# A change to a kernel

A Trainium2 kernel in raw Bass. Each change is traced through the code before it is run; then its result is given, and at the end why.

## The kernel

This version passes the check below.

~~~python
from contextlib import ExitStack
import concourse.bass as bass
from concourse import mybir
ALU = mybir.AluOpType
ACT = mybir.ActivationFunctionType
F32 = mybir.dt.float32
I32 = mybir.dt.int32
P = 128
DMA = 16
def dlrm_tower(nc, dense_ctx, ids, tables, W1, b1, W2, b2, W3, out):
    batch, F = ids.shape
    D = tables[0].shape[1]
    ND = dense_ctx.shape[1]
    H1, H2 = W1.shape[1], W2.shape[1]
    TILES = batch // P
    UT = 2
    UNITS = TILES // UT
    UB = UT * P
    GROUP = 4
    QP = P // GROUP
    PAIRS = F * (F - 1) // 2
    K1 = -(-(PAIRS + ND) // P)
    C1, C2 = H1 // P, H2 // P
    BANK = 512
    assert D == P and F <= QP and PAIRS + ND == W1.shape[0] and TILES % UT == 0
    TG = [(f, min(f + 4, F)) for f in range(0, F, 4)]
    NT = len(TG)
    T_DVE, T_ACT = (NT + 1) // 2, NT // 2
    SG = 8
    NS = P // GROUP // SG
    segments = []
    row = 0
    for i in range(F - 1):
        j = i + 1
        while j < F:
            n = min(F - j, P - row % P)
            segments.append((i, j, n, row // P, row % P))
            row, j = row + n, j + n
    dense_row = (row // P, row % P)
    assert row == PAIRS and row % P + ND <= P
    ZD = DMA * (len(segments) + 1)
    M_STEPS = C1 + C2 + 1
    with ExitStack() as ctx:
        def sb(name, shape, dt=F32):
            return ctx.enter_context(nc.sbuf_tensor(name, shape, dt))
        def sem(name):
            return ctx.enter_context(nc.semaphore(name))
        ids_sb = sb("ids_sb", [P, TILES, F], I32)
        idx = sb("idx", [P, UT, F], I32)
        dense_sb = sb("dense_sb", [P, TILES, ND])
        denseT = sb("denseT", [ND, TILES, P])
        W1_sb = sb("W1_sb", [P, K1, H1])
        W2_sb = sb("W2_sb", [P, C1, H2])
        W3_sb = sb("W3_sb", [P, C2])
        b1_sb = sb("b1_sb", [P, C1])
        b2_sb = sb("b2_sb", [P, C2])
        ident = sb("ident", [P, P])
        E = [sb(f"E{u}", [P, F, D]) for u in range(UT)]
        ET = [sb(f"ET{u}", [P, P, QP]) for u in range(UT)]
        Gs = [sb(f"Gs{u}", [F, F, P]) for u in range(UT)]
        Z = sb("Z", [P, K1, UB])
        h1 = sb("h1", [P, C1, UB])
        h2 = sb("h2", [P, C2, UB])
        y_sb = sb("y_sb", [1, P, TILES])
        psT = [ctx.enter_context(nc.psum_tensor(f"psT{n}", [P, 4, P], F32)) for n in range(2)]
        psG = [ctx.enter_context(nc.psum_tensor(f"psG{n}", [P, 2, BANK], F32)) for n in range(2)]
        psM = [ctx.enter_context(nc.psum_tensor(f"psM{n}", [P, BANK], F32)) for n in range(2)]
        ids_landed = sem("ids_landed")
        dense_landed = sem("dense_landed")
        weights_landed = sem("weights_landed")
        cleared = sem("cleared")
        ident_ready = sem("ident_ready")
        idx_ready = sem("idx_ready")
        gathered = [[sem(f"gathered{u}_{q}") for q in range(NT)] for u in range(UT)]
        dense_t_done = sem("dense_t_done")
        dense_ready = sem("dense_ready")
        t_done = sem("t_done")
        et_dve = sem("et_dve")
        et_act = sem("et_act")
        g_done = sem("g_done")
        gs_dve = sem("gs_dve")
        gs_act = sem("gs_act")
        z_landed = [sem(f"z_landed{u}") for u in range(UT)]
        m_done = sem("m_done")
        relu_done = sem("relu_done")
        y_ready = sem("y_ready")
        out_landed = sem("out_landed")
        block = ctx.enter_context(nc.Block())
        dense_banks = [psT[0], psT[1], psM[0], psM[1]]
        DG = TILES // 4
        @block.sync
        def _(sp):
            sp.dma_start(ids_sb[:], ids.rearrange("(p t) f -> p t f", t=TILES)).then_inc(ids_landed, DMA)
            sp.dma_start(dense_sb[:], dense_ctx.rearrange("(p t) f -> p t f", t=TILES)).then_inc(dense_landed, DMA)
            for c in range(K1):
                n = min(P, W1.shape[0] - c * P)
                sp.dma_start(W1_sb[0:n, c, :], W1[c * P:c * P + n, :]).then_inc(weights_landed, DMA)
            sp.dma_start(W2_sb[:], W2.rearrange("(c p) n -> p c n", p=P)).then_inc(weights_landed, DMA)
            with nc.allow_non_contiguous_dma("vectors, once"):
                sp.dma_start(W3_sb[:], W3.rearrange("(c p) n -> p (c n)", p=P)).then_inc(weights_landed, DMA)
                sp.dma_start(b1_sb[:], b1.rearrange("(c p) -> p c", p=P)).then_inc(weights_landed, DMA)
                sp.dma_start(b2_sb[:], b2.rearrange("(c p) -> p c", p=P)).then_inc(weights_landed, DMA)
            sp.wait_ge(dense_ready, DG)
            def scatter_tile(i, u, first):
                t = UT * i + u
                sp.wait_ge(gs_dve, NS * t + NS)
                sp.wait_ge(gs_act, NS * t + NS)
                if not first:
                    sp.wait_ge(m_done, M_STEPS * (i - 1) + C1)
                for fi, j, n, c, r in segments:
                    sp.dma_start(Z[r:r + n, c, u * P:(u + 1) * P], Gs[u][fi:fi + 1, j:j + n, :])\
                      .then_inc(z_landed[u], DMA)
                c, r = dense_row
                sp.dma_start(Z[r:r + ND, c, u * P:(u + 1) * P], denseT[:, bass.ts(t, 1), :])\
                  .then_inc(z_landed[u], DMA)
            for u in range(UT):
                scatter_tile(0, u, True)
            with sp.Fori(1, UNITS) as i:
                for u in range(UT):
                    scatter_tile(i, u, False)
            sp.wait_ge(y_ready, UNITS)
            sp.dma_start(out.rearrange("b o -> o b"), y_sb[:, :, :].rearrange("o p t -> o (p t)"))\
              .then_inc(out_landed, DMA)
            sp.wait_ge(out_landed, DMA)
        @block.gpsimd
        def _(pool):
            pool.memset(ident[:], 0.0).then_inc(cleared, 1)
            for u in range(UT):
                pool.memset(ET[u][:, :, F:], 0.0).then_inc(cleared, 1)
            pool.wait_ge(cleared, 1 + UT)
            pool.affine_select(out=ident[:], in_=ident[:], compare_op=ALU.not_equal, fill=1.0, base=0,
                               pattern=[[-1, P]], channel_multiplier=1).then_inc(ident_ready, 1)
            def gather_tile(i, u, first):
                t = UT * i + u
                pool.wait_ge(idx_ready, t + 1)
                for q, (f0, f1) in enumerate(TG):
                    if not first:
                        pool.wait_ge(t_done, NT * (t - UT) + q + 1)
                        pool.reg_add(turns, turns, 1)
                    for f in range(f0, f1):
                        pool.indirect_dma_start(
                            E[u][:, f, :], None, tables[f],
                            bass.IndirectOffsetOnAxis(ap=idx[:, u, f:f + 1], axis=0),
                        ).then_inc(gathered[u][q], DMA)
            turns = pool.alloc_register("turns")
            pool.reg_mov(turns, 0)
            for u in range(UT):
                gather_tile(0, u, True)
            with pool.Fori(1, UNITS) as i:
                for u in range(UT):
                    gather_tile(i, u, False)
        @block.tensor
        def _(pe):
            pe.wait_ge(ident_ready, 1)
            pe.wait_ge(dense_landed, DMA)
            for g in range(DG):
                for k in range(4):
                    last = pe.transpose(dense_banks[g][0:ND, k * P:(k + 1) * P] if g >= 2 else
                                        dense_banks[g][0:ND, k, :], dense_sb[:, 4 * g + k, :], ident[:])
                last.then_inc(dense_t_done, 1)
            def transposes(i, u):
                t = UT * i + u
                for q, (f0, f1) in enumerate(TG):
                    pe.wait_ge(gathered[u][q], DMA * (f1 - f0) * (i + 1))
                    if q >= 2:
                        if q % 2:
                            pe.wait_ge(et_act, T_ACT * t + (q - 1) // 2)
                        else:
                            pe.wait_ge(et_dve, T_DVE * t + q // 2)
                    elif not (isinstance(t, int) and t == 0):
                        pe.wait_ge(et_dve if q else et_act, (T_DVE if q else T_ACT) * t)
                    else:
                        pe.wait_ge(dense_ready, DG)
                    for f in range(f0, f1):
                        last = pe.transpose(psT[(u + q) % 2][:, f - f0, :], E[u][:, f, :], ident[:])
                    last.then_inc(t_done, 1)
            def dot_products(i, u, first):
                t = UT * i + u
                pe.wait_ge(et_dve, T_DVE * t + T_DVE)
                pe.wait_ge(et_act, T_ACT * t + T_ACT)
                for s in range(NS):
                    if not (first and s < 2):
                        pe.wait_ge(gs_dve, NS * t + s - 1)
                        pe.wait_ge(gs_act, NS * t + s - 1)
                    for m in range(SG):
                        b = GROUP * (s * SG + m)
                        stationary = ET[u][:, b:b + GROUP, :].rearrange("d b f -> d (b f)")
                        moving = ET[u][:, b:b + GROUP, 0:F]
                        half = SG // 2
                        last = pe.matmul(psG[s % 2][:, m // half, (m % half) * GROUP * F:(m % half + 1) * GROUP * F],
                                         stationary, moving, start=True, stop=True)
                    last.then_inc(g_done, 1)
            def mlp(i, first):
                for u in range(UT):
                    pe.wait_ge(z_landed[u], ZD * i + ZD)
                if first:
                    pe.wait_ge(weights_landed, DMA * (K1 + 4))
                for m in range(C1):
                    if m == 0:
                        if not first:
                            pe.wait_ge(y_ready, i)
                            pe.wait_ge(relu_done, (C1 + C2) * i)
                    elif m >= 2:
                        pe.wait_ge(relu_done, (C1 + C2) * i + m - 1)
                    for c in range(K1):
                        n = min(P, W1.shape[0] - c * P)
                        last = pe.matmul(psM[m % 2][:, 0:UB], W1_sb[0:n, c, m * P:(m + 1) * P], Z[0:n, c, :],
                                         start=(c == 0), stop=(c == K1 - 1))
                    last.then_inc(m_done, 1)
                pe.wait_ge(relu_done, (C1 + C2) * i + C1)
                for m in range(C2):
                    for c in range(C1):
                        last = pe.matmul(psM[(C1 + m) % 2][:, 0:UB], W2_sb[:, c, m * P:(m + 1) * P], h1[:, c, :],
                                         start=(c == 0), stop=(c == C1 - 1))
                    last.then_inc(m_done, 1)
                pe.wait_ge(relu_done, (C1 + C2) * i + C1 + C2)
                for c in range(C2):
                    last = pe.matmul(psM[0][0:1, 0:UB], W3_sb[:, c:c + 1], h2[:, c, :],
                                     start=(c == 0), stop=(c == C2 - 1))
                last.then_inc(m_done, 1)
            transposes(0, 0)
            transposes(0, 1)
            dot_products(0, 0, True)
            with pe.Fori(1, UNITS) as i:
                transposes(i, 0)
                dot_products(i - 1, 1, False)
                transposes(i, 1)
                dot_products(i, 0, False)
                mlp_unit = i - 1
                mlp(mlp_unit, False)
            dot_products(UNITS - 1, 1, False)
            mlp(UNITS - 1, False)
        def copy_et(eng, copy, i, u, q, first, done):
            t = UT * i + u
            f0, f1 = TG[q]
            eng.wait_ge(t_done, NT * t + q + 1)
            if not first:
                eng.wait_ge(g_done, NS * (t - UT) + NS)
            dst = ET[u][:, :, f0:f1].rearrange("d p f -> d f p")
            copy(dst, psT[(u + q) % 2][:, 0:f1 - f0, :]).then_inc(done, 1)
        def copy_gs(eng, copy, i, u, quarters, first, done):
            t = UT * i + u
            if not first:
                eng.wait_ge(z_landed[u], ZD * i)
            for s in range(NS):
                eng.wait_ge(g_done, NS * t + s + 1)
                for g in quarters:
                    src = psG[s % 2][QP * g:QP * g + F, :, 0:SG // 2 * GROUP * F]\
                        .rearrange("i h (n c) -> i h n c", c=GROUP * F)[:, :, :, g * F:(g + 1) * F]
                    dst = Gs[u][:, :, s * SG * GROUP:(s + 1) * SG * GROUP]\
                        .rearrange("i j (h n c) -> i h n j c", h=2, c=GROUP)[:, :, :, :, g]
                    last = copy(dst, src)
                last.then_inc(done, 1)
        @block.vector
        def _(dve):
            dve.wait_ge(ids_landed, DMA)
            for u in range(UT):
                dve.tensor_copy(idx[:, u, :], ids_sb[:, u, :]).then_inc(idx_ready, 1)
            for g in range(2):
                dve.wait_ge(dense_t_done, g + 1)
                dve.tensor_copy(denseT[:, 4 * g:4 * g + 4, :], psT[g][0:ND, :, :]).then_inc(dense_ready, 1)
            dve.wait_ge(cleared, 1 + UT)
            def tile_in(i, u, first):
                for q in range(0, NT, 2):
                    copy_et(dve, dve.tensor_copy, i, u, q, first, et_dve)
            def next_indices(i, u):
                dve.tensor_copy(idx[:, u:u + 1, :], ids_sb[:, bass.ts(UT * (i + 1) + u, 1), :]).then_inc(idx_ready, 1)
            def write_y(i, first):
                dve.wait_ge(m_done, M_STEPS * i + M_STEPS)
                dve.tensor_copy(y_sb[:, :, bass.ds(UT * i, UT)].rearrange("o p t -> o t p"),
                                psM[0][0:1, 0:UB].rearrange("o (t p) -> o t p", t=UT)).then_inc(y_ready, 1)
            tile_in(0, 0, True)
            next_indices(0, 0)
            tile_in(0, 1, True)
            next_indices(0, 1)
            copy_gs(dve, dve.tensor_copy, 0, 0, (0, 1), True, gs_dve)
            with dve.Fori(1, UNITS - 1) as i:
                tile_in(i, 0, False)
                next_indices(i, 0)
                copy_gs(dve, dve.tensor_copy, i - 1, 1, (0, 1), False, gs_dve)
                tile_in(i, 1, False)
                next_indices(i, 1)
                copy_gs(dve, dve.tensor_copy, i, 0, (0, 1), False, gs_dve)
                write_y(i - 1, False)
            i = UNITS - 1
            tile_in(i, 0, False)
            copy_gs(dve, dve.tensor_copy, i - 1, 1, (0, 1), False, gs_dve)
            tile_in(i, 1, False)
            copy_gs(dve, dve.tensor_copy, i, 0, (0, 1), False, gs_dve)
            write_y(i - 1, False)
            copy_gs(dve, dve.tensor_copy, i, 1, (0, 1), False, gs_dve)
            write_y(i, False)
        @block.scalar
        def _(act):
            for g in range(2, DG):
                act.wait_ge(dense_t_done, g + 1)
                act.copy(denseT[:, 4 * g:4 * g + 4, :],
                         dense_banks[g][0:ND, :].rearrange("d (t p) -> d t p", t=4)).then_inc(dense_ready, 1)
            act.wait_ge(weights_landed, DMA * (K1 + 4))
            def tile_in(i, u, first):
                for q in range(1, NT, 2):
                    copy_et(act, act.copy, i, u, q, first, et_act)
            def relus(i):
                for m in range(C1):
                    act.wait_ge(m_done, M_STEPS * i + m + 1)
                    act.activation(h1[:, m, :], psM[m % 2][:, 0:UB], ACT.Relu, bias=b1_sb[:, m:m + 1])\
                       .then_inc(relu_done, 1)
                for m in range(C2):
                    act.wait_ge(m_done, M_STEPS * i + C1 + m + 1)
                    act.activation(h2[:, m, :], psM[(C1 + m) % 2][:, 0:UB], ACT.Relu, bias=b2_sb[:, m:m + 1])\
                       .then_inc(relu_done, 1)
            tile_in(0, 0, True)
            tile_in(0, 1, True)
            copy_gs(act, act.copy, 0, 0, (2, 3), True, gs_act)
            with act.Fori(1, UNITS) as i:
                tile_in(i, 0, False)
                copy_gs(act, act.copy, i - 1, 1, (2, 3), False, gs_act)
                tile_in(i, 1, False)
                copy_gs(act, act.copy, i, 0, (2, 3), False, gs_act)
                relus(i - 1)
            copy_gs(act, act.copy, UNITS - 1, 1, (2, 3), False, gs_act)
            relus(UNITS - 1)
def kernel(**inputs):
    import numpy as np
    import concourse.bacc as bacc
    from concourse.bass_utils import run_bass_kernel_spmd
    nc = bacc.Bacc("TRN2", target_bir_lowering=False, num_devices=1)
    arrays, aps = {}, {}
    for name, value in inputs.items():
        arrays[f"in_{name}"] = np.ascontiguousarray(value)
        a = arrays[f"in_{name}"]
        aps[name] = nc.dram_tensor(f"in_{name}", a.shape, mybir.dt.from_np(a.dtype), kind="ExternalInput").ap()
    batch, features = inputs["ids"].shape
    out = nc.dram_tensor("y_out", (batch, 1), F32, kind="ExternalOutput").ap()
    dlrm_tower(nc, aps["dense_ctx"], aps["ids"], [aps[f"tbl_{f}"] for f in range(features)],
               aps["W_top1"], aps["b_top1"], aps["W_top2"], aps["b_top2"], aps["W_top3"], out)
    result = run_bass_kernel_spmd(nc, [arrays], core_ids=[0])
    return result.results[0]["y_out"]
~~~

## The check

Each version is built for the chip and then run in the instruction-level simulator with its race detector on. The run must end, and the outputs must be finite and agree with the reference within bounds. A version can fail by a data race, a semaphore race, a deadlock, NaN or inf, wrong values, a read of memory that it has not written, or a refusal by the build. The simulator fills memory that was never written with NaN and refuses most reads of bytes that still belong to an earlier tile.

## Change 1, to the kernel above

~~~diff
--- before.py
+++ after.py
@@ -4,9 +4,21 @@
 ALU = mybir.AluOpType
 ACT = mybir.ActivationFunctionType
 F32 = mybir.dt.float32
+F32R = mybir.dt.float32r
 I32 = mybir.dt.int32
 P = 128
 DMA = 16
+SPLIT_ROWS = 125
+ONEHOT = (4, 12, 16, 19, 22, 24, 25, 26)
+GATHERED = ((0, 1, 4), (5, 1, 4), (9, 1, 3), (13, 1, 3), (17, 3, 3), (18, 3, 2))
+def spread(few, many):
+    steps, taken = [], 0
+    for n, step in enumerate(few):
+        steps.append(step)
+        upto = len(many) * (n + 1) // len(few)
+        steps += many[taken:upto]
+        taken = upto
+    return steps
 def dlrm_tower(nc, dense_ctx, ids, tables, W1, b1, W2, b2, W3, out):
     batch, F = ids.shape
     D = tables[0].shape[1]
@@ -21,13 +33,24 @@
     PAIRS = F * (F - 1) // 2
     K1 = -(-(PAIRS + ND) // P)
     C1, C2 = H1 // P, H2 // P
-    BANK = 512
     assert D == P and F <= QP and PAIRS + ND == W1.shape[0] and TILES % UT == 0
-    TG = [(f, min(f + 4, F)) for f in range(0, F, 4)]
+    TG = [[f0 + step * n for n in range(count)] for f0, step, count in GATHERED]
     NT = len(TG)
-    T_DVE, T_ACT = (NT + 1) // 2, NT // 2
-    SG = 8
+    TH = NT // 2
+    assert NT % 2 == 0 and sorted(sum(TG, []) + list(ONEHOT)) == list(range(F))
+    slot_of = {f: n for n, f in enumerate(sum(TG, []))}
+    NF = len(slot_of)
+    NO = len(ONEHOT)
+    VR = SPLIT_ROWS
+    chunks = [tables[f].shape[0] // VR for f in ONEHOT]
+    first_chunk = [sum(chunks[:n]) for n in range(NO)]
+    CMAX = max(chunks)
+    kinds = sorted(set(chunks))
+    RP = NO // 2
+    assert all(tables[f].shape[0] % VR == 0 for f in ONEHOT) and NO % 4 == 0
+    SG = 4
     NS = P // GROUP // SG
+    VQ, AQ = (0,), (1, 2, 3)
     segments = []
     row = 0
     for i in range(F - 1):
@@ -39,44 +62,85 @@
     dense_row = (row // P, row % P)
     assert row == PAIRS and row % P + ND <= P
     ZD = DMA * (len(segments) + 1)
-    M_STEPS = C1 + C2 + 1
+    MS = C1 + C2 + 1
+    RELUS = C1 + C2
+    WEIGHT_DMAS = K1 + 4
+    g_steps = [("G", s) for s in range(NS)]
+    o_steps = [("O", k) for k in range(NO)]
+    t_steps = [("T", q) for q in range(NT)]
+    m_steps = [("M", m) for m in range(MS)]
+    PHASE_A = spread(t_steps, g_steps + o_steps)
+    PHASE_B = spread(t_steps, [g_steps[0]] + [step for n in range(MS) for step in (m_steps[n], g_steps[n + 1])])
+    assert MS + 1 == NS
     with ExitStack() as ctx:
         def sb(name, shape, dt=F32):
             return ctx.enter_context(nc.sbuf_tensor(name, shape, dt))
+        def bank(name):
+            return ctx.enter_context(nc.psum_tensor(name, [P, 4, P], F32))
         def sem(name):
             return ctx.enter_context(nc.semaphore(name))
         ids_sb = sb("ids_sb", [P, TILES, F], I32)
         idx = sb("idx", [P, UT, F], I32)
-        dense_sb = sb("dense_sb", [P, TILES, ND])
-        denseT = sb("denseT", [ND, TILES, P])
+        rows = sb("rows", [P, TILES, QP + ND])
+        idsT = sb("idsT", [F, TILES, P], F32R)
+        wide = sb("wide", [P, TILES * P])
+        denseT = wide[0:ND, :].rearrange("d (t p) -> d t p", t=TILES)
+        y_sb = wide[QP:QP + 1, :].rearrange("o (p t) -> o p t", t=TILES)
         W1_sb = sb("W1_sb", [P, K1, H1])
         W2_sb = sb("W2_sb", [P, C1, H2])
         W3_sb = sb("W3_sb", [P, C2])
         b1_sb = sb("b1_sb", [P, C1])
         b2_sb = sb("b2_sb", [P, C2])
         ident = sb("ident", [P, P])
-        E = [sb(f"E{u}", [P, F, D]) for u in range(UT)]
-        ET = [sb(f"ET{u}", [P, P, QP]) for u in range(UT)]
-        Gs = [sb(f"Gs{u}", [F, F, P]) for u in range(UT)]
+        select = sb("select", [F, NO, VR], F32R)
+        number = [sb(f"number{c}", [VR, c], I32) for c in kinds]
+        numberf = [sb(f"numberf{c}", [VR, c]) for c in kinds]
+        high = sb("high", [VR, sum(chunks), D], F32R)
+        low = sb("low", [VR, sum(chunks), D], F32R)
+        index = sb("index", [VR, 2, 2, UB])
+        onehot = [sb(f"onehot{n}", [VR, CMAX, UB], F32R) for n in range(2)]
+        E = [sb(f"E{u}", [P, NF, D]) for u in range(UT)]
+        ET = sb("ET", [P, UT, P, QP])
+        Gs_all = sb("Gs_all", [P, F, P])
+        Gs = [Gs_all[P // UT * u:P // UT * u + F, :, :] for u in range(UT)]
+        raw = [Gs_all[0:VR, n * F // 2:n * F // 2 + CMAX, :] for n in range(2)]
         Z = sb("Z", [P, K1, UB])
         h1 = sb("h1", [P, C1, UB])
         h2 = sb("h2", [P, C2, UB])
-        y_sb = sb("y_sb", [1, P, TILES])
-        psT = [ctx.enter_context(nc.psum_tensor(f"psT{n}", [P, 4, P], F32)) for n in range(2)]
-        psG = [ctx.enter_context(nc.psum_tensor(f"psG{n}", [P, 2, BANK], F32)) for n in range(2)]
-        psM = [ctx.enter_context(nc.psum_tensor(f"psM{n}", [P, BANK], F32)) for n in range(2)]
+        psT = [bank(f"psT{n}") for n in range(2)]
+        psG = [bank(f"psG{n}") for n in range(2)]
+        psM = bank("psM")
+        psR = bank("psR")
+        psO = [bank(f"psO{n}") for n in range(2)]
+        def flat(b):
+            return b[:, :, :].rearrange("p a b -> p (a b)")
+        def half(b, n):
+            return flat(b)[:, n * UB:(n + 1) * UB]
         ids_landed = sem("ids_landed")
         dense_landed = sem("dense_landed")
         weights_landed = sem("weights_landed")
         cleared = sem("cleared")
         ident_ready = sem("ident_ready")
+        numbers_made = sem("numbers_made")
+        rows_ready = sem("rows_ready")
+        select_ready = sem("select_ready")
+        raw_landed = [sem(f"raw_landed{n}") for n in range(2)]
+        high_ready = sem("high_ready")
+        low_ready = sem("low_ready")
         idx_ready = sem("idx_ready")
         gathered = [[sem(f"gathered{u}_{q}") for q in range(NT)] for u in range(UT)]
-        dense_t_done = sem("dense_t_done")
-        dense_ready = sem("dense_ready")
+        slot_free = sem("slot_free")
+        rows_t_done = sem("rows_t_done")
+        rows_t_dve = sem("rows_t_dve")
+        rows_t_act = sem("rows_t_act")
         t_done = sem("t_done")
         et_dve = sem("et_dve")
         et_act = sem("et_act")
+        r_done = sem("r_done")
+        index_ready = sem("index_ready")
+        onehot_ready = sem("onehot_ready")
+        o_done = sem("o_done")
+        o_copied = sem("o_copied")
         g_done = sem("g_done")
         gs_dve = sem("gs_dve")
         gs_act = sem("gs_act")
@@ -86,27 +150,42 @@
         y_ready = sem("y_ready")
         out_landed = sem("out_landed")
         block = ctx.enter_context(nc.Block())
-        dense_banks = [psT[0], psT[1], psM[0], psM[1]]
-        DG = TILES // 4
+        def wait_since(eng, semaphore, count):
+            if not (isinstance(count, int) and count <= 0):
+                eng.wait_ge(semaphore, count)
+        row_banks = [psT[0], psT[1], psG[0], psG[1]]
+        RG = TILES // 4
+        assert RG == len(row_banks)
+        def weight_rows(c):
+            return min(P, W1.shape[0] - c * P)
         @block.sync
         def _(sp):
             sp.dma_start(ids_sb[:], ids.rearrange("(p t) f -> p t f", t=TILES)).then_inc(ids_landed, DMA)
-            sp.dma_start(dense_sb[:], dense_ctx.rearrange("(p t) f -> p t f", t=TILES)).then_inc(dense_landed, DMA)
+            def load_table(k):
+                c = chunks[k]
+                sp.dma_start(raw[k % 2][:, 0:c, :], tables[ONEHOT[k]].rearrange("(p c) d -> p c d", c=c))\
+                  .then_inc(raw_landed[k % 2], DMA)
+            load_table(0)
+            sp.dma_start(rows[:, :, QP:], dense_ctx.rearrange("(p t) f -> p t f", t=TILES)).then_inc(dense_landed, DMA)
+            load_table(1)
+            for k in range(2, NO):
+                sp.wait_ge(low_ready, k - 1)
+                load_table(k)
             for c in range(K1):
-                n = min(P, W1.shape[0] - c * P)
+                n = weight_rows(c)
                 sp.dma_start(W1_sb[0:n, c, :], W1[c * P:c * P + n, :]).then_inc(weights_landed, DMA)
             sp.dma_start(W2_sb[:], W2.rearrange("(c p) n -> p c n", p=P)).then_inc(weights_landed, DMA)
             with nc.allow_non_contiguous_dma("vectors, once"):
                 sp.dma_start(W3_sb[:], W3.rearrange("(c p) n -> p (c n)", p=P)).then_inc(weights_landed, DMA)
                 sp.dma_start(b1_sb[:], b1.rearrange("(c p) -> p c", p=P)).then_inc(weights_landed, DMA)
                 sp.dma_start(b2_sb[:], b2.rearrange("(c p) -> p c", p=P)).then_inc(weights_landed, DMA)
-            sp.wait_ge(dense_ready, DG)
+            sp.wait_ge(rows_t_act, RG)
             def scatter_tile(i, u, first):
                 t = UT * i + u
                 sp.wait_ge(gs_dve, NS * t + NS)
                 sp.wait_ge(gs_act, NS * t + NS)
                 if not first:
-                    sp.wait_ge(m_done, M_STEPS * (i - 1) + C1)
+                    sp.wait_ge(m_done, MS * (i - 1) + C1)
                 for fi, j, n, c, r in segments:
                     sp.dma_start(Z[r:r + n, c, u * P:(u + 1) * P], Gs[u][fi:fi + 1, j:j + n, :])\
                       .then_inc(z_landed[u], DMA)
@@ -119,31 +198,29 @@
                 for u in range(UT):
                     scatter_tile(i, u, False)
             sp.wait_ge(y_ready, UNITS)
-            sp.dma_start(out.rearrange("b o -> o b"), y_sb[:, :, :].rearrange("o p t -> o (p t)"))\
-              .then_inc(out_landed, DMA)
+            sp.dma_start(out.rearrange("b o -> o b"), y_sb.rearrange("o p t -> o (p t)")).then_inc(out_landed, DMA)
             sp.wait_ge(out_landed, DMA)
         @block.gpsimd
         def _(pool):
-            pool.memset(ident[:], 0.0).then_inc(cleared, 1)
-            for u in range(UT):
-                pool.memset(ET[u][:, :, F:], 0.0).then_inc(cleared, 1)
-            pool.wait_ge(cleared, 1 + UT)
-            pool.affine_select(out=ident[:], in_=ident[:], compare_op=ALU.not_equal, fill=1.0, base=0,
-                               pattern=[[-1, P]], channel_multiplier=1).then_inc(ident_ready, 1)
             def gather_tile(i, u, first):
                 t = UT * i + u
                 pool.wait_ge(idx_ready, t + 1)
-                for q, (f0, f1) in enumerate(TG):
+                pool.sem_inc(slot_free, 1)
+                for q, group in enumerate(TG):
                     if not first:
                         pool.wait_ge(t_done, NT * (t - UT) + q + 1)
-                        pool.reg_add(turns, turns, 1)
-                    for f in range(f0, f1):
+                        pool.sem_inc(slot_free, 1)
+                    for f in group:
                         pool.indirect_dma_start(
-                            E[u][:, f, :], None, tables[f],
+                            E[u][:, slot_of[f], :], None, tables[f],
                             bass.IndirectOffsetOnAxis(ap=idx[:, u, f:f + 1], axis=0),
                         ).then_inc(gathered[u][q], DMA)
-            turns = pool.alloc_register("turns")
-            pool.reg_mov(turns, 0)
+            pool.memset(ident[:], 0.0).then_inc(cleared, 1)
+            pool.wait_ge(cleared, 1)
+            pool.affine_select(out=ident[:], in_=ident[:], compare_op=ALU.not_equal, fill=1.0, base=0,
+                               pattern=[[-1, P]], channel_multiplier=1).then_inc(ident_ready, 1)
+            for n, c in enumerate(kinds):
+                pool.iota(number[n][:], pattern=[[1, c]], base=0, channel_multiplier=c).then_inc(numbers_made, 1)
             for u in range(UT):
                 gather_tile(0, u, True)
             with pool.Fori(1, UNITS) as i:
@@ -152,174 +229,272 @@
         @block.tensor
         def _(pe):
             pe.wait_ge(ident_ready, 1)
+            pe.wait_ge(rows_ready, 1)
             pe.wait_ge(dense_landed, DMA)
-            for g in range(DG):
-                for k in range(4):
-                    last = pe.transpose(dense_banks[g][0:ND, k * P:(k + 1) * P] if g >= 2 else
-                                        dense_banks[g][0:ND, k, :], dense_sb[:, 4 * g + k, :], ident[:])
-                last.then_inc(dense_t_done, 1)
-            def transposes(i, u):
+            for g in range(RG):
+                for n in range(4):
+                    last = pe.transpose(row_banks[g][0:QP + ND, n, :], rows[:, 4 * g + n, :], ident[:])
+                last.then_inc(rows_t_done, 1)
+            def T(i, u, q, first):
                 t = UT * i + u
-                for q, (f0, f1) in enumerate(TG):
-                    pe.wait_ge(gathered[u][q], DMA * (f1 - f0) * (i + 1))
-                    if q >= 2:
-                        if q % 2:
-                            pe.wait_ge(et_act, T_ACT * t + (q - 1) // 2)
-                        else:
-                            pe.wait_ge(et_dve, T_DVE * t + q // 2)
-                    elif not (isinstance(t, int) and t == 0):
-                        pe.wait_ge(et_dve if q else et_act, (T_DVE if q else T_ACT) * t)
-                    else:
-                        pe.wait_ge(dense_ready, DG)
-                    for f in range(f0, f1):
-                        last = pe.transpose(psT[(u + q) % 2][:, f - f0, :], E[u][:, f, :], ident[:])
-                    last.then_inc(t_done, 1)
-            def dot_products(i, u, first):
+                pe.wait_ge(gathered[u][q], DMA * len(TG[q]) * (i + 1))
+                if q >= 2 or not first:
+                    pe.wait_ge(et_act if q % 2 else et_dve, TH * t + q // 2)
+                else:
+                    pe.wait_ge(rows_t_dve, RG)
+                    pe.wait_ge(rows_t_act, RG)
+                for n, f in enumerate(TG[q]):
+                    last = pe.transpose(psT[q % 2][:, n, :], E[u][:, slot_of[f], :], ident[:])
+                last.then_inc(t_done, 1)
+            def R(i, r):
+                for n in range(2):
+                    last = pe.matmul(half(psR, n)[0:VR, :], select[:, 2 * r + n, :], idsT[:, bass.ts(i, UT), :],
+                                     start=True, stop=True)
+                last.then_inc(r_done, 1)
+            def O(i, k, first, last_unit):
+                n = NO * i + k
+                pe.wait_ge(onehot_ready, n + 1)
+                if not (first and k < 2):
+                    pe.wait_ge(o_copied, n - 1)
+                r = k // 2 + 2
+                indices_follow = k % 2 and (r < RP or not last_unit)
+                if indices_follow:
+                    pe.wait_ge(index_ready, RP * i + k // 2 + 2)
+                for c in range(chunks[k]):
+                    for part in (high, low):
+                        last = pe.matmul(half(psO[k % 2], 0), part[:, first_chunk[k] + c, :], onehot[k % 2][:, c, :],
+                                         start=(c == 0 and part is high), stop=(c == chunks[k] - 1 and part is low))
+                last.then_inc(o_done, 1)
+                if indices_follow:
+                    R(i + r // RP, r % RP)
+            def G(i, u, s, first):
                 t = UT * i + u
-                pe.wait_ge(et_dve, T_DVE * t + T_DVE)
-                pe.wait_ge(et_act, T_ACT * t + T_ACT)
-                for s in range(NS):
-                    if not (first and s < 2):
-                        pe.wait_ge(gs_dve, NS * t + s - 1)
-                        pe.wait_ge(gs_act, NS * t + s - 1)
-                    for m in range(SG):
-                        b = GROUP * (s * SG + m)
-                        stationary = ET[u][:, b:b + GROUP, :].rearrange("d b f -> d (b f)")
-                        moving = ET[u][:, b:b + GROUP, 0:F]
-                        half = SG // 2
-                        last = pe.matmul(psG[s % 2][:, m // half, (m % half) * GROUP * F:(m % half + 1) * GROUP * F],
-                                         stationary, moving, start=True, stop=True)
-                    last.then_inc(g_done, 1)
-            def mlp(i, first):
-                for u in range(UT):
-                    pe.wait_ge(z_landed[u], ZD * i + ZD)
-                if first:
-                    pe.wait_ge(weights_landed, DMA * (K1 + 4))
-                for m in range(C1):
-                    if m == 0:
-                        if not first:
-                            pe.wait_ge(y_ready, i)
-                            pe.wait_ge(relu_done, (C1 + C2) * i)
-                    elif m >= 2:
-                        pe.wait_ge(relu_done, (C1 + C2) * i + m - 1)
+                if s == 0:
+                    pe.wait_ge(et_dve, TH * t + TH)
+                    pe.wait_ge(et_act, TH * t + TH)
+                    pe.wait_ge(o_copied, NO * i + NO)
+                if not (first and s < 2):
+                    pe.wait_ge(gs_dve, NS * t + s - 1)
+                    pe.wait_ge(gs_act, NS * t + s - 1)
+                for m in range(SG):
+                    b = GROUP * (s * SG + m)
+                    stationary = ET[:, u, b:b + GROUP, :].rearrange("d b f -> d (b f)")
+                    moving = ET[:, u, b:b + GROUP, 0:F]
+                    last = pe.matmul(flat(psG[s % 2])[:, m * GROUP * F:(m + 1) * GROUP * F],
+                                     stationary, moving, start=True, stop=True)
+                last.then_inc(g_done, 1)
+            def M(i, m):
+                if m == 0:
+                    for u in range(UT):
+                        pe.wait_ge(z_landed[u], ZD * i + ZD)
+                    wait_since(pe, y_ready, i)
+                else:
+                    pe.wait_ge(relu_done, RELUS * i + m)
+                if m < C1:
                     for c in range(K1):
-                        n = min(P, W1.shape[0] - c * P)
-                        last = pe.matmul(psM[m % 2][:, 0:UB], W1_sb[0:n, c, m * P:(m + 1) * P], Z[0:n, c, :],
+                        n = weight_rows(c)
+                        last = pe.matmul(half(psM, 0), W1_sb[0:n, c, m * P:(m + 1) * P], Z[0:n, c, :],
                                          start=(c == 0), stop=(c == K1 - 1))
-                    last.then_inc(m_done, 1)
-                pe.wait_ge(relu_done, (C1 + C2) * i + C1)
-                for m in range(C2):
+                elif m < C1 + C2:
                     for c in range(C1):
-                        last = pe.matmul(psM[(C1 + m) % 2][:, 0:UB], W2_sb[:, c, m * P:(m + 1) * P], h1[:, c, :],
+                        last = pe.matmul(half(psM, 0), W2_sb[:, c, (m - C1) * P:(m - C1 + 1) * P], h1[:, c, :],
                                          start=(c == 0), stop=(c == C1 - 1))
-                    last.then_inc(m_done, 1)
-                pe.wait_ge(relu_done, (C1 + C2) * i + C1 + C2)
-                for c in range(C2):
-                    last = pe.matmul(psM[0][0:1, 0:UB], W3_sb[:, c:c + 1], h2[:, c, :],
-                                     start=(c == 0), stop=(c == C2 - 1))
+                else:
+                    for c in range(C2):
+                        last = pe.matmul(half(psM, 0)[0:1, :], W3_sb[:, c:c + 1], h2[:, c, :],
+                                         start=(c == 0), stop=(c == C2 - 1))
                 last.then_inc(m_done, 1)
-            transposes(0, 0)
-            transposes(0, 1)
-            dot_products(0, 0, True)
-            with pe.Fori(1, UNITS) as i:
-                transposes(i, 0)
-                dot_products(i - 1, 1, False)
-                transposes(i, 1)
-                dot_products(i, 0, False)
-                mlp_unit = i - 1
-                mlp(mlp_unit, False)
-            dot_products(UNITS - 1, 1, False)
-            mlp(UNITS - 1, False)
+            pe.wait_ge(rows_t_dve, RG)
+            pe.wait_ge(select_ready, 1)
+            R(0, 0)
+            pe.wait_ge(index_ready, 1)
+            R(0, 1)
+            def unit(i, first=False, last_unit=False):
+                for step, n in PHASE_A:
+                    if step == "T":
+                        T(i, 0, n, first)
+                    elif step == "O":
+                        O(i, n, first, last_unit)
+                    elif not first:
+                        G(i - 1, 1, n, False)
+                for step, n in PHASE_B:
+                    if step == "T":
+                        T(i, 1, n, False)
+                    elif step == "G":
+                        G(i, 0, n, first)
+                    elif not first:
+                        M(i - 1, n)
+            unit(0, first=True)
+            pe.wait_ge(weights_landed, DMA * WEIGHT_DMAS)
+            unit(1)
+            with pe.Fori(2, UNITS - 1) as i:
+                unit(i)
+            unit(UNITS - 1, last_unit=True)
+            for s in range(NS):
+                G(UNITS - 1, 1, s, False)
+            for m in range(MS):
+                M(UNITS - 1, m)
         def copy_et(eng, copy, i, u, q, first, done):
             t = UT * i + u
-            f0, f1 = TG[q]
+            f0, step, count = GATHERED[q]
             eng.wait_ge(t_done, NT * t + q + 1)
             if not first:
                 eng.wait_ge(g_done, NS * (t - UT) + NS)
-            dst = ET[u][:, :, f0:f1].rearrange("d p f -> d f p")
-            copy(dst, psT[(u + q) % 2][:, 0:f1 - f0, :]).then_inc(done, 1)
-        def copy_gs(eng, copy, i, u, quarters, first, done):
+            dst = ET[:, u, :, f0:f0 + step * (count - 1) + 1:step].rearrange("d p f -> d f p")
+            copy(dst, psT[q % 2][:, 0:count, :]).then_inc(done, 1)
+        def copy_gs(eng, copy, i, u, s, quarters, done):
             t = UT * i + u
-            if not first:
-                eng.wait_ge(z_landed[u], ZD * i)
-            for s in range(NS):
-                eng.wait_ge(g_done, NS * t + s + 1)
-                for g in quarters:
-                    src = psG[s % 2][QP * g:QP * g + F, :, 0:SG // 2 * GROUP * F]\
-                        .rearrange("i h (n c) -> i h n c", c=GROUP * F)[:, :, :, g * F:(g + 1) * F]
-                    dst = Gs[u][:, :, s * SG * GROUP:(s + 1) * SG * GROUP]\
-                        .rearrange("i j (h n c) -> i h n j c", h=2, c=GROUP)[:, :, :, :, g]
-                    last = copy(dst, src)
-                last.then_inc(done, 1)
+            if s == 0:
+                wait_since(eng, z_landed[u], ZD * i)
+            eng.wait_ge(g_done, NS * t + s + 1)
+            for g in quarters:
+                src = flat(psG[s % 2])[QP * g:QP * g + F, 0:SG * GROUP * F]\
+                    .rearrange("i (n c) -> i n c", c=GROUP * F)[:, :, g * F:(g + 1) * F]
+                dst = Gs[u][:, :, s * SG * GROUP:(s + 1) * SG * GROUP]\
+                    .rearrange("i j (n c) -> i n j c", c=GROUP)[:, :, :, g]
+                last = copy(dst, src)
+            last.then_inc(done, 1)
         @block.vector
         def _(dve):
+            dve.memset(rows[:, :, F:QP], 0.0)
             dve.wait_ge(ids_landed, DMA)
             for u in range(UT):
                 dve.tensor_copy(idx[:, u, :], ids_sb[:, u, :]).then_inc(idx_ready, 1)
-            for g in range(2):
-                dve.wait_ge(dense_t_done, g + 1)
-                dve.tensor_copy(denseT[:, 4 * g:4 * g + 4, :], psT[g][0:ND, :, :]).then_inc(dense_ready, 1)
-            dve.wait_ge(cleared, 1 + UT)
-            def tile_in(i, u, first):
-                for q in range(0, NT, 2):
-                    copy_et(dve, dve.tensor_copy, i, u, q, first, et_dve)
-            def next_indices(i, u):
-                dve.tensor_copy(idx[:, u:u + 1, :], ids_sb[:, bass.ts(UT * (i + 1) + u, 1), :]).then_inc(idx_ready, 1)
-            def write_y(i, first):
-                dve.wait_ge(m_done, M_STEPS * i + M_STEPS)
+            dve.tensor_copy(rows[:, :, 0:F], ids_sb[:]).then_inc(rows_ready, 1)
+            dve.memset(ET[:, :, :, F:], 0.0)
+            dve.wait_ge(ident_ready, 1)
+            for k, f in enumerate(ONEHOT):
+                last = dve.tensor_copy(select[:, k, :], ident[0:F, f:f + 1].to_broadcast([F, VR]))
+            last.then_inc(select_ready, 1)
+            dve.wait_ge(numbers_made, len(kinds))
+            for n in range(len(kinds)):
+                last = dve.tensor_copy(numberf[n][:], number[n][:])
+            last.then_inc(numbers_made, 1)
+            for g in range(RG):
+                dve.wait_ge(rows_t_done, g + 1)
+                dve.tensor_copy(idsT[:, 4 * g:4 * g + 4, :], row_banks[g][0:F, :, :]).then_inc(rows_t_dve, 1)
+            def split_low(k):
+                c0, c = first_chunk[k], chunks[k]
+                dve.wait_ge(high_ready, k + 1)
+                dve.tensor_tensor(low[:, c0:c0 + c, :], raw[k % 2][:, 0:c, :],
+                                  high[:, c0:c0 + c, :].bitcast(F32), ALU.subtract).then_inc(low_ready, 1)
+            def H(i, k, first=False):
+                n = NO * i + k
+                dve.wait_ge(index_ready, RP * i + k // 2 + 1)
+                if not first:
+                    dve.wait_ge(o_done, n - 1)
+                for c in range(chunks[k]):
+                    last = dve.tensor_scalar(onehot[k % 2][:, c, :], index[:, k // 2 % 2, k % 2, :],
+                                             numberf[kinds.index(chunks[k])][:, c:c + 1], None, ALU.is_equal)
+                last.then_inc(onehot_ready, 1)
+            dve.wait_ge(numbers_made, len(kinds) + 1)
+            for k in range(2):
+                split_low(k)
+                H(0, k, True)
+            def unit(i, first=False, last_unit=False):
+                for step, n in PHASE_A:
+                    if step == "T" and n % 2 == 0:
+                        copy_et(dve, dve.tensor_copy, i, 0, n, first, et_dve)
+                    elif step == "T" and n == NT - 1:
+                        next_indices(i, 0, last_unit)
+                    elif step == "O":
+                        if first and n + 2 < NO:
+                            split_low(n + 2)
+                        if n + 2 < NO:
+                            H(i, n + 2)
+                        elif not last_unit:
+                            H(i + 1, n + 2 - NO)
+                    elif step == "G" and not first:
+                        copy_gs(dve, dve.tensor_copy, i - 1, 1, n, VQ, gs_dve)
+                for step, n in PHASE_B:
+                    if step == "T" and n % 2 == 0:
+                        copy_et(dve, dve.tensor_copy, i, 1, n, first, et_dve)
+                    elif step == "T" and n == NT - 1:
+                        next_indices(i, 1, last_unit)
+                    elif step == "G":
+                        copy_gs(dve, dve.tensor_copy, i, 0, n, VQ, gs_dve)
+                    elif step == "M" and n == MS - 1 and not first:
+                        write_y(i - 1)
+            def next_indices(i, u, last_unit):
+                if not last_unit:
+                    dve.wait_ge(t_done, NT * (UT * i + u) + NT)
+                    dve.tensor_copy(idx[:, u:u + 1, :], ids_sb[:, bass.ts(UT * (i + 1) + u, 1), :])\
+                       .then_inc(idx_ready, 1)
+            def write_y(i):
+                dve.wait_ge(m_done, MS * i + MS)
                 dve.tensor_copy(y_sb[:, :, bass.ds(UT * i, UT)].rearrange("o p t -> o t p"),
-                                psM[0][0:1, 0:UB].rearrange("o (t p) -> o t p", t=UT)).then_inc(y_ready, 1)
-            tile_in(0, 0, True)
-            next_indices(0, 0)
-            tile_in(0, 1, True)
-            next_indices(0, 1)
-            copy_gs(dve, dve.tensor_copy, 0, 0, (0, 1), True, gs_dve)
-            with dve.Fori(1, UNITS - 1) as i:
-                tile_in(i, 0, False)
-                next_indices(i, 0)
-                copy_gs(dve, dve.tensor_copy, i - 1, 1, (0, 1), False, gs_dve)
-                tile_in(i, 1, False)
-                next_indices(i, 1)
-                copy_gs(dve, dve.tensor_copy, i, 0, (0, 1), False, gs_dve)
-                write_y(i - 1, False)
-            i = UNITS - 1
-            tile_in(i, 0, False)
-            copy_gs(dve, dve.tensor_copy, i - 1, 1, (0, 1), False, gs_dve)
-            tile_in(i, 1, False)
-            copy_gs(dve, dve.tensor_copy, i, 0, (0, 1), False, gs_dve)
-            write_y(i - 1, False)
-            copy_gs(dve, dve.tensor_copy, i, 1, (0, 1), False, gs_dve)
-            write_y(i, False)
+                                half(psM, 0)[0:1, :].rearrange("o (t p) -> o t p", t=UT)).then_inc(y_ready, 1)
+            unit(0, first=True)
+            unit(1)
+            with dve.Fori(2, UNITS - 1) as i:
+                unit(i)
+            unit(UNITS - 1, last_unit=True)
+            for s in range(NS):
+                copy_gs(dve, dve.tensor_copy, UNITS - 1, 1, s, VQ, gs_dve)
+            write_y(UNITS - 1)
         @block.scalar
         def _(act):
-            for g in range(2, DG):
-                act.wait_ge(dense_t_done, g + 1)
-                act.copy(denseT[:, 4 * g:4 * g + 4, :],
-                         dense_banks[g][0:ND, :].rearrange("d (t p) -> d t p", t=4)).then_inc(dense_ready, 1)
-            act.wait_ge(weights_landed, DMA * (K1 + 4))
-            def tile_in(i, u, first):
-                for q in range(1, NT, 2):
-                    copy_et(act, act.copy, i, u, q, first, et_act)
-            def relus(i):
-                for m in range(C1):
-                    act.wait_ge(m_done, M_STEPS * i + m + 1)
-                    act.activation(h1[:, m, :], psM[m % 2][:, 0:UB], ACT.Relu, bias=b1_sb[:, m:m + 1])\
-                       .then_inc(relu_done, 1)
-                for m in range(C2):
-                    act.wait_ge(m_done, M_STEPS * i + C1 + m + 1)
-                    act.activation(h2[:, m, :], psM[(C1 + m) % 2][:, 0:UB], ACT.Relu, bias=b2_sb[:, m:m + 1])\
-                       .then_inc(relu_done, 1)
-            tile_in(0, 0, True)
-            tile_in(0, 1, True)
-            copy_gs(act, act.copy, 0, 0, (2, 3), True, gs_act)
-            with act.Fori(1, UNITS) as i:
-                tile_in(i, 0, False)
-                copy_gs(act, act.copy, i - 1, 1, (2, 3), False, gs_act)
-                tile_in(i, 1, False)
-                copy_gs(act, act.copy, i, 0, (2, 3), False, gs_act)
-                relus(i - 1)
-            copy_gs(act, act.copy, UNITS - 1, 1, (2, 3), False, gs_act)
-            relus(UNITS - 1)
+            def split_high(k):
+                c0, c = first_chunk[k], chunks[k]
+                act.wait_ge(raw_landed[k % 2], DMA * (k // 2 + 1))
+                act.copy(high[:, c0:c0 + c, :], raw[k % 2][:, 0:c, :]).then_inc(high_ready, 1)
+            def copy_o(i, k, first):
+                n = NO * i + k
+                act.wait_ge(o_done, n + 1)
+                if not first:
+                    act.wait_ge(g_done, NS * UT * i)
+                act.copy(ET[:, :, :, ONEHOT[k]], half(psO[k % 2], 0).rearrange("d (u p) -> d u p", u=UT))\
+                   .then_inc(o_copied, 1)
+            def copy_index(i, r, first=False):
+                n = RP * i + r
+                act.wait_ge(r_done, n + 1)
+                if not first:
+                    act.wait_ge(onehot_ready, 2 * n - 2)
+                act.copy(index[:, r % 2, :, :], flat(psR)[0:VR, :].rearrange("v (n b) -> v n b", n=2))\
+                   .then_inc(index_ready, 1)
+            def relu(i, m):
+                act.wait_ge(m_done, MS * i + m + 1)
+                h, n, b = (h1, m, b1_sb) if m < C1 else (h2, m - C1, b2_sb)
+                act.activation(h[:, n, :], half(psM, 0), ACT.Relu, bias=b[:, n:n + 1]).then_inc(relu_done, 1)
+            split_high(0)
+            for g in range(RG):
+                act.wait_ge(rows_t_done, g + 1)
+                act.copy(denseT[:, 4 * g:4 * g + 4, :], row_banks[g][QP:QP + ND, :, :]).then_inc(rows_t_act, 1)
+            split_high(1)
+            copy_index(0, 0, True)
+            copy_index(0, 1, True)
+            def unit(i, first=False, last_unit=False):
+                for step, n in PHASE_A:
+                    if step == "T" and n % 2:
+                        copy_et(act, act.copy, i, 0, n, first, et_act)
+                    elif step == "O":
+                        if first and n + 2 < NO:
+                            split_high(n + 2)
+                        copy_o(i, n, first)
+                        r = n // 2 + 2
+                        if n % 2 and r < RP:
+                            copy_index(i, r)
+                        elif n % 2 and not last_unit:
+                            copy_index(i + 1, r - RP)
+                    elif step == "G" and not first:
+                        copy_gs(act, act.copy, i - 1, 1, n, AQ, gs_act)
+                for step, n in PHASE_B:
+                    if step == "T" and n % 2:
+                        copy_et(act, act.copy, i, 1, n, first, et_act)
+                    elif step == "G":
+                        copy_gs(act, act.copy, i, 0, n, AQ, gs_act)
+                    elif step == "M" and n < RELUS and not first:
+                        relu(i - 1, n)
+            unit(0, first=True)
+            act.wait_ge(weights_landed, DMA * WEIGHT_DMAS)
+            unit(1)
+            with act.Fori(2, UNITS - 1) as i:
+                unit(i)
+            unit(UNITS - 1, last_unit=True)
+            for s in range(NS):
+                copy_gs(act, act.copy, UNITS - 1, 1, s, AQ, gs_act)
+            for m in range(RELUS):
+                relu(UNITS - 1, m)
 def kernel(**inputs):
     import numpy as np
     import concourse.bacc as bacc
~~~

### Trace

1. Hunks, in order.
 - Constants: `SPLIT_ROWS` 125, eight `ONEHOT` features, six `GATHERED` groups, `spread`.
 - Shapes: TG, NT, TH, chunks, SG = 4, NS, VQ/AQ, PHASE_A, PHASE_B.
 - Buffers: rows, idsT, wide (denseT and y_sb), select, number/numberf, high/low, index, onehot, smaller E, one ET, Gs_all aliased by raw; PSUM psT×2, psG×2, psM, psR, psO×2.
 - Semaphores for row transposes, indices, one-hots, tables; slot_free.
 - SP: table loads. Pool: ident, iotas, gathers.
 - PE: steps T, R, O, G, M. DVE and ACT: matching steps.

2. Numbers. TG holds 4+4+3+3+3+2 = 19 features, ONEHOT 8, and the assert on `range(F)` gives F = 27, PAIRS = 351, row 351 % 128 = 95. `RG == len(row_banks)` gives TILES = 16, UNITS = 8. SG = 4 gives NS = 8, so `MS + 1 == NS` demands MS = 7, C1 + C2 = 6. H1 and H2 are not printed; 512 and 256 would fit. NT = 6, TH = 3. PHASE_A is T0 G0 G1 T1 G2 G3 G4 T2 G5 G6 G7 T3 O0 O1 T4 O2 O3 O4 T5 O5 O6 O7. PHASE_B is T0 G0 M0 T1 G1 M1 G2 T2 M2 G3 T3 M3 G4 M4 T4 G5 M5 T5 G6 M6 G7.

3. Space. Eight [P, 4, P] fp32 tensors are eight 2 KiB banks, exactly PSUM. A G step fills 4·4·27 = 432 ≤ 512 columns. In SBUF the parts without tables come to about 115 KB with the shapes above; high and low add 1024 B per chunk and onehot 2048·CMAX. With 8 chunks per table that is 82 KB, about 197 KB in all. Table sizes are not printed, so the total cannot be formed exactly. The raw halves begin at rows 0 and 13 of 27, so CMAX ≤ 13 keeps them apart; the sizes are unseen.

4. Row transposes. Does PE read an unfilled column of `rows`? Columns 0–26 and 27–31 come from DVE before `rows_ready`, the rest from the dense DMA under `dense_landed`. All 32+ND output rows are then defined. DVE reads `row_banks[g][0:F]` and ACT reads `[QP:QP + ND]` of one bank at once: partitions 0–26 and 32 upward are different quadrants, which the Trainium skill's PSUM page allows. T0 and T1 of unit 0 wait for both `rows_t_dve` and `rows_t_act` at RG, freeing psT and psG.

5. Table split. `load_table(k)` waits `low_ready` ≥ k − 1, so raw[k % 2] was consumed by split_low(k − 2), which itself waited for `high_ready` ≥ k − 1. At k = 2: low_ready ≥ 1. ACT at O0 runs split_high(2), needing only split_low(0), which DVE ran before the units. At O5: split_high(7) needs low_ready ≥ 6, met by split_low(5) at DVE's O3. No cycle is present.

6. Does copy_gs overwrite raw while it is read? G(0,0,0) waits `o_copied` ≥ 8, from O7, from `onehot_ready` ≥ 8, issued by DVE after split_low(7). That chain also covers the last high copy and table DMA, so the alias closes there.

7. One-hot chain. O(k) waits `onehot_ready` n+1. H(k) waits `o_done` n − 1, so O(n − 2) has left onehot[k % 2]. O waits `o_copied` n − 1, so psO[k % 2] was copied. At O0 of a middle unit i = 3, n = 24: H 24 was issued at O6 of unit 2, where it waits o_done 23, that is O 22 = O6. It also waits index_ready 13; R(3,0) was issued after O5 of unit 2. Good.

8. psR and index. R number n follows O with k odd, n = 4i + k//2 + 2, after `index_ready` ≥ n, so every earlier copy is over. At k = 1 of unit 0 the wait is 2, given by the two preliminary copies. copy_index n waits `onehot_ready` ≥ 2n − 2, meaning both H readers of slot n − 2 are done; at O1 that is 2, at O7 of unit 0 it is 8 (H7 issued at O5). In the last unit, r ≥ 4 is skipped alike by PE and ACT, and H(i+1) by DVE. Counts agree.

9. Values. iota gives p·c + j, matching `"(p c) d -> p c d"`. Two `start=True` matmuls into psR touch disjoint halves and do not accumulate further, so the second clearing bits leaves data alone. Could F32R spoil the results? The skill does not state its rounding. high is the value written as F32R and low the remainder, so the pair restores the fp32 row; one-hot values are exact and the needed ids small. select zeros the other ids, which stay finite.

10. ET. copy_et of tile t waits g_done 8(t − 2) + 8. copy_o of unit i writes both halves after `g_done` ≥ 16i, when G(i−1,1) is finished; PE issues those G steps ahead of O0. G s = 0 waits et_dve, et_act at 3t + 3 and o_copied 8i + 8, so every column is written, the memset of 27–31 preceding et_dve in DVE's FIFO. Slices 17:24:3 and 18:22:3 name 17,20,23 and 18,21, disjoint from ONEHOT.

11. PSUM reuse. T with q = 4 waits et_dve 3t + 2, bank 0 copied for q = 0, 2. q = 5 likewise on act. G s = 0 waits gs 8t − 1, covering s = 6 of the tile before, bank 0. DVE reads quadrant 0 and ACT quadrants 1–3 of one psG bank, again apart. M uses psM alone: each M after the first waits for all earlier relus, M0 waits y_ready ≥ i.

12. Gather indices. Could next_indices overwrite idx under a gather? It waits t_done 6t + 6, which requires every gather of tile t landed. Gather into E[u] waits t_done of the same group two tiles before. slot_free is only incremented, never waited on.

13. Scatter and deadlock. M(i−1,0) needs z_landed ZD·i in both halves; scatter (i−1,1) needs gs from PHASE_A of unit i, and m_done 7(i−2) + 4 from unit i−1. copy_gs(i,0,0) needs scatter (i−1,0), available earlier. In the last unit, after PHASE_B, G(7,1), then M(7) follow on PE, with matching tails on DVE and ACT. Weights follow the tables on SP, and PE, ACT wait for them only after unit 0, so SP can get there.

14. numbers_made takes Pool's increments, then one from DVE issued after waiting for all of Pool's; the later wait len(kinds) + 1 therefore needs every one. numberf read-after-write on DVE is covered by it. The pointer scalar and in0 both start at partition 0.

15. denseT and y_sb sit on different partitions of wide (0 upward and 32), so no bytes are shared. Operands are legal as far as the stated rules go: Pool touches only SBUF, and each F32R operand is written as F32R by ACT or DVE.

16. No fault was found. The riskiest access is raw inside Gs_all, closed by `pe.wait_ge(o_copied, NO * i + NO)` ahead of the first G. What remains is unseen table sizes and F32R rules of the builder. The forecast is a pass.

Verdict before the run: it passes the check (chance of passing: 78 in 100).

### Result

The version passed the check.

## Why change 1 passed

A near version deadlocked:

~~~text
DeadlockException: Deadlock detected!
simulate(): machine quiescent with 40 timeline(s) still parked — deadlock:
  core 0 I-150: parked on SemWait { wait: SyncWait { sync_type: semaphore, id: 138, ant_name: Some("gs_dve"), wait_mode: sem_ge_reg, wait_value: None, wait_reg: Some("SP_tmp_147") }, receive_overhead_ns: 0 }
  core 0 I-1938: parked on SemWait { wait: SyncWait { sync_type: semaphore, id: 133, ant_name: Some("index_ready"), wait_mode: sem_ge_imm, wait_value: Some(33), wait_reg: None }, receive_overhead_ns: 29 }
~~~

From that version to this one:

~~~diff
--- before.py
+++ after.py
@@ -257,5 +257,7 @@
                 if not (first and k < 2):
                     pe.wait_ge(o_copied, n - 1)
-                if k % 2:
+                r = k // 2 + 2
+                indices_follow = k % 2 and (r < RP or not last_unit)
+                if indices_follow:
                     pe.wait_ge(index_ready, RP * i + k // 2 + 2)
                 for c in range(chunks[k]):
@@ -264,10 +266,6 @@
                                          start=(c == 0 and part is high), stop=(c == chunks[k] - 1 and part is low))
                 last.then_inc(o_done, 1)
-                if k % 2:
-                    r = k // 2 + 2
-                    if r < RP:
-                        R(i, r)
-                    elif not last_unit:
-                        R(i + 1, r - RP)
+                if indices_follow:
+                    R(i + r // RP, r % RP)
             def G(i, u, s, first):
                 t = UT * i + u
~~~

The easiest place to break is PE's wait on `index_ready` in the last unit. ACT raises it once per `copy_index`. With RP = 4 and UNITS = 8, numbers 0 to 31 are copied, because `elif n % 2 and not last_unit` drops the copies for a unit 8. The count therefore ends at 32.

O(7, 7) would ask for `RP * i + k // 2 + 2` = 28 + 3 + 2 = 33. `indices_follow = k % 2 and (r < RP or not last_unit)` is false there (r = 5), so that wait is skipped together with its R. O(7, 5), with r = 4, skips a wait for 32. The largest wait left on PE is 31, at O(7, 3); DVE's H(7, 7) waits for 28 + 3 + 1 = 32, which is posted.

The near version waited under a bare `if k % 2:` and guarded only the R. Its message shows `index_ready` with `wait_value: Some(33)`, one more than is ever posted; the parked engine is likely PE. O7 then never raises `o_done`, ACT never raises `o_copied`, and G(7, 0) cannot start. SP's wait on `gs_dve` is likely scatter (7, 0), a consequence.

The rule comes from the code, and the message confirms it: a wait may not exceed the increments that are issued. `assert RG == len(row_banks)` with an even TILES leaves 16 or 18, since `RG = TILES // 4` rounds down; the 33 in the message, 4 · (UNITS − 1) + 5, gives UNITS = 8 and so TILES = 16.

The trace in hindsight. The forecast was right. Step 8 decided it: "r ≥ 4 is skipped alike by PE and ACT". It did not set the last wait against the total: 32 increments, while the skipped wait at O(7, 7) would be 33.

Step 2's reason for TILES = 16 falls short: the assert it names also admits 18.

Step 3 rested on unseen table sizes and H1, H2. Step 9 rested on F32R rounding. Step 15's "no bytes are shared" needs ND ≤ 32; the assert `row % P + ND <= P` with row % P = 95 allows 33, and ND is not printed.

The pass settles these doubts for this input in the simulator and build; a run on a chip is not run.

To carry over. When a software-pipelined loop issues work for the next unit, count in the last unit the increments the producer really posts, and check that each wait guarding the dropped work is dropped under the same condition.
